# A change to a kernel

A Trainium2 kernel in Tile. Each change is traced through the code before it is run; then its result is given, and at the end why.

## The inputs

The reference program's inputs, by name, type and shape:

~~~text
x: float32 [4, 8, 512, 512]
L0_conv_Wq: float32 [512, 512]
L0_conv_bnq_g: float32 [512]
L0_conv_bnq_b: float32 [512]
L0_conv_bnq_m: float32 [512]
L0_conv_bnq_v: float32 [512]
L0_conv_Wk: float32 [512, 512]
L0_conv_bnk_g: float32 [512]
L0_conv_bnk_b: float32 [512]
L0_conv_bnk_m: float32 [512]
L0_conv_bnk_v: float32 [512]
L0_conv_Wv: float32 [512, 512]
L0_conv_bnv_g: float32 [512]
L0_conv_bnv_b: float32 [512]
L0_conv_bnv_m: float32 [512]
L0_conv_bnv_v: float32 [512]
L0_conv_Wp: float32 [512, 512]
L0_conv_bnp_g: float32 [512]
L0_conv_bnp_b: float32 [512]
L0_conv_bnp_m: float32 [512]
L0_conv_bnp_v: float32 [512]
L0_conv_bias_table: float32 [1023, 8]
L0_conv_gate_scale: float32 [512]
L0_conv_gate_shift: float32 [512]
L1_conv_w: float32 [8, 1, 13, 13]
L2_conv_weight: float32 [8, 8, 3, 3]
L2_conv_bias: float32 [8]
L3_conv_weight: float32 [8, 8, 3, 3]
L3_conv_bias: float32 [8]
~~~

## The kernel

This version passes the check below. Parts that the changes do not touch are left out, as marked.

~~~python
import math
from contextlib import ExitStack
import numpy as np
import concourse.bass as bass
import concourse.tile as tile
from concourse import bass_isa, mybir
from concourse._compat import with_exitstack
from concourse.masks import make_identity
F32 = mybir.dt.float32
BF16 = mybir.dt.bfloat16
F16 = mybir.dt.float16
F32R = mybir.dt.float32r
# ... lines 13 to 15 left out
PSUM = bass.MemoryType.PSUM
P = 128
T, B, N, D, H = 4, 8, 512, 512, 8
DH = D // H
NC = N // P
SQ = 32
G = 4
PAIR = B // G
EPS = 1e-5
MAX_Q = 127.0
ROUND = 12582912.0
K1, R1 = 13, 6
PH, NV = 4, D // 4
W1_IN, W1_OUT = 28, 16
W1_N = N // W1_OUT
X1_R, X1_U = N + 2 * R1, (D + 2 * R1) // PH
SHIFTS = 4
# ... lines 33 to 62 stand in the diff
    slide = np.zeros((K1, PH, W1_IN + W1_OUT - 1, PH), np.float32)
    for d in range(K1):
        slide[d, np.arange(PH), W1_OUT - 1 + d, np.arange(PH)] = 1
    eye = np.zeros((P // PH, PH, SHIFTS, W1_OUT, PH), np.float32)
# ... lines 67 to 79 stand in the diff
    x_in = i["x"]
    x1d = [[tc.dram_tile([X1_R, PH * X1_U], F32, name=f"x1_{t}_{b}") for b in range(B)] for t in range(T)]
    x2d = [tc.dram_tile([N * B, D], F32, name=f"x2_{t}") for t in range(T)]
    const = ctx.enter_context(tc.tile_pool(name="const", bufs=1))
    small = ctx.enter_context(tc.tile_pool(name="small", bufs=2))
    n_c = i["c128"].shape[1] - SHIFTS * M1
    c128 = const.tile([P, n_c], F32, name="c128")
    nc.gpsimd.dma_start(c128, i["c128"][:, :n_c])
    at = 0
    def part(n):
# ... lines 90 to 97 stand in the diff
    avg = const.tile([P, P], F32, name="avg")
    nc.vector.memset(avg, 1.0 / n_half)
    avg_quarter = const.tile([P, P], F32, name="avg_quarter")
    nc.vector.memset(avg_quarter, 0.5 / n_half)
    avg_same = const.tile([P, P], F32, name="avg_same")
    neg_half = const.tile([P, 4 * G], F32, name="neg_half")
    nc.vector.memset(neg_half, -0.5)
    def group_steps(stats, n_groups, n, mask, weights, psum, name, n_each=D // 2, bufs=2):
        mean, m2 = stats[:, :, :, 1], stats[:, :, :, 2]
        gs = [P, n_groups]
        buf = small.tile([P, n_groups, n], F32, tag="gbuf", name=f"gbuf_{name}")
        part_sum = small.tile(gs, F32, tag="gsum", name=f"gsum_{name}")
        m = small.tile(gs, F32, tag=f"gmean_{bufs}", name=f"gmean_{name}", bufs=bufs)
        r = small.tile(gs, F32, tag=f"grstd_{bufs}", name=f"grstd_{name}", bufs=bufs)
        masks = mask.unsqueeze(1).to_broadcast([P, n_groups, n]) if mask is not None else None
        def over_partitions(src):
            nc.vector.tensor_reduce(part_sum, src, AX.X, ALU.add)
            yield
            ps = psum.tile(gs, F32, tag="misc", name=f"gps_{name}")
            nc.tensor.matmul(ps, lhsT=weights, rhs=part_sum, start=True, stop=True)
            yield
            return ps
        if mask is None:
            nc.vector.tensor_copy(m, (yield from over_partitions(mean)))
        else:
            nc.vector.tensor_mul(buf, mean, masks)
            nc.vector.tensor_copy(m, (yield from over_partitions(buf)))
        nc.vector.tensor_sub(buf, mean, m.unsqueeze(2).to_broadcast([P, n_groups, n]))
        nc.vector.tensor_mul(buf, buf, buf)
        nc.vector.scalar_tensor_tensor(
            buf, m2, 1.0 / n_each, buf, op0=ALU.mult, op1=ALU.add
        )
        if mask is not None:
            nc.vector.tensor_mul(buf, buf, masks)
        nc.vector.tensor_scalar_add(r, (yield from over_partitions(buf)), EPS)
        nc.gpsimd.tensor_tensor(r, r, neg_half[:, :n_groups], op=ALU.pow)
        return m, r
    def group_stats(*args, **kwargs):
        steps = group_steps(*args, **kwargs)
        while True:
            try:
                next(steps)
            except StopIteration as end:
# ... lines 141 to 147 stand in the diff
        m, r = group_stats(
            st1[g].rearrange("p t b c k (h z) -> p t (b c k h) z", z=3), T, PAIR * NC * 4, None,
            avg_quarter, psum, f"x1_{g}", n_each=D // 4,
        )
        nc.vector.tensor_copy(r1[:, g, :], r)
# ... lines 153 to 158 stand in the diff
        )
    nc.vector.tensor_scalar_mul(avg_same, same, 1.0 / n_half)
# ... lines 161 to 177 stand in the diff
        layer1.group(0)
        for g in range(1, G):
            if g == 1:
                with ExitStack() as behind:
# ... lines 182 to 194 stand in the diff
):
    nc = tc.nc
    half_scale = 0.5 / math.sqrt(D)
    ps_mm = s.enter_context(tc.tile_pool(name="ps_mm", bufs=4, space=PSUM))
    ps_b = s.enter_context(tc.tile_pool(name="ps_b", bufs=2, space=PSUM))
    ps_1 = s.enter_context(tc.tile_pool(name="ps_1", bufs=1, space=PSUM))
    wpool = s.enter_context(tc.tile_pool(name="w0", bufs=1))
    n_x1 = W1_N * X1_U
    wv = shared.tile([P, NC * D], F32, tag="v", name="w_v")
    wkq = shared.tile([P, max(2 * NC * D, n_x1)], F32, tag="kq", name="w_kq")
    wT = {
        n: w.rearrange("p (c d) -> p c d", c=NC)
        for n, w in (("v", wv), ("k", wkq[:, : NC * D]), ("q", wkq[:, NC * D : 2 * NC * D]))
    }
    eye = shared.tile([K1_P, SHIFTS, M1], F32, name="eye")
    c_twice = {n: wpool.tile([P, D], F32, name=f"c2_{n}") for n in "vkp"}
    toep = [wpool.tile([P, H, NC * P + N - P], BF16, name=f"toep_{j}") for j in range(3)]
    wpT = [wpool.tile([P, NC, D], F32R, name=f"wp_{j}") for j in range(2)]
    cols = wpool.tile([P, len(COLS), NC], F32, name="cols")
    a_half = wpool.tile([P, 4, NC], F32, name="a_half")
    c_half = wpool.tile([P, 4, NC], F32, name="c_half")
    xp = s.enter_context(tc.tile_pool(name="x0", bufs=6))
    xqp = s.enter_context(tc.tile_pool(name="xq0", bufs=1))
    small0 = s.enter_context(tc.tile_pool(name="s0", bufs=4))
    x1p = s.enter_context(tc.tile_pool(name="x1p", bufs=2))
    state = s.enter_context(tc.tile_pool(name="state", bufs=1))
    work = s.enter_context(tc.tile_pool(name="work", bufs=1))
    def load_weights(n, engine):
        rows = i[f"wT_{n}"].rearrange("(q c a) e -> q a c e", c=NC, a=SQ)
        for q in range(P // SQ):
            engine.dma_start(wT[n][q * SQ : (q + 1) * SQ], rows[q])
    nc.scalar.dma_start(cols.rearrange("p a b -> p (a b)"), i["cols"])
    bn = cols[:, :16, :].rearrange("p (n s) c -> p n s c", s=4)
    def batch_norms():
        neg_half = wpool.tile([P, 4, NC], F32, name="nh0")
# ... lines 230 to 235 left out
        nc.vector.scalar_tensor_tensor(
            c, bn[:, :3, 2, :], -1.0, a_half[:, :3, :], op0=ALU.mult, op1=ALU.mult
        )
        op = nc.vector.scalar_tensor_tensor(
            c, bn[:, :3, 1, :], 0.5, c, op0=ALU.mult, op1=ALU.add
        )
        return op.ins
    def as_rows_of(cols):
        n = cols.shape[1]
        ps = ps_mm.tile([n, P], F32, tag="mm", name="ps_rows")
        nc.tensor.transpose(ps, cols, ident)
        rows = wpool.tile([4 * NC, P], F32, tag="rows", name="rows", bufs=2)
        nc.scalar.copy(rows[:n], ps)
        return rows[:n]
    def along_free(rows, j):
        n = rows.shape[0]
        ps = ps_mm.tile([P, D], F32, tag="mm", name="ps_free")
        for c in range(NC):
            at = NC * j + c
# ... lines 255 to 261 left out
    def prepare_in(n):
        j = "qkvp".index(n)
        scale = along_free(a_rows, j)
# ... lines 265 to 268 left out
    def split_bias():
        n_e = n_h // 3
        parts = tc.dram_tile([3, H * n_h], BF16, name="bias_parts")
        src = state.tile([3 * H, n_e], F32, tag="h_o", name="bias_table")
        nc.scalar.dma_start(src, bass.AP(i["table"].tensor, 0, [[n_e, 3 * H], [1, n_e]]))
        part = state.tile([3 * H, 3, n_e], BF16, tag="h_p", name="bias_part")
# ... lines 275 to 299 left out
    def prepare_out(wp32):
        gate_scale, gate_shift = cols[:, 16, :], cols[:, 17, :]
        shift = ps_1.tile([P, NC], F32, tag="misc", name="shift")
# ... lines 303 to 315 left out
        scale = work.tile([P, D], F32, tag="v", name="scale_p", bufs=3)
# ... lines 317 to 329 left out
    def load_x(b, t, name):
        got = []
        for c in range(NC):
            xt = xp.tile([P, D], F32, tag="x", name=f"{name}_{b}_{t}_{c}")
# ... lines 334 to 336 left out
    def load_quarters(b, t):
        xt = xqp.tile([P, N // SQ, P], F32, tag="xq", name=f"xq_{b}_{t}")
        rows = x_in[t, b].rearrange("(j s) (q f) -> q s j f", s=SQ, f=P)
# ... lines 340 to 342 left out
    def as_rows(xt):
        flat = xt.rearrange("p j f -> p (j f)")
# ... lines 345 to 372 left out
    def potential(ps, n, c, t):
        before = c_twice[n] if t == 0 else h_of[n][:, c, :]
# ... lines 375 to 395 left out
    def project_in(n, c, xn, got, t):
        ps = ps_mm.tile([P, D], F32, tag="mm", name="ps_in")
        cut = slice(c * P, (c + 1) * P)
        for k in range(NC):
            lhsT, rhs = (wT["q"][:, k, cut], xn[k]) if n == "q" else (xn[k][:, cut], wT[n][:, k, :])
            mm = nc.tensor.matmul(ps, lhsT=lhsT, rhs=rhs, start=k == 0, stop=k == NC - 1)
# ... lines 402 to 410 left out
        kv = ps_1.tile([P, NC, P], F32, tag="misc", name="ps_kv")
# ... lines 412 to 452 left out
    def project_out(so, c, xt, b, t):
        dst = x1d[t][b]
        last = D + 2 * R1 - 1
        ps = ps_mm.tile([P, D], F32, tag="mm", name="ps_out")
# ... lines 457 to 464 left out
        by_phase = xt.rearrange("p (v g) -> p g v", g=PH)
# ... lines 466 to 483 left out
        flat = x1.rearrange("p f u -> p (f u)")
        at = R1 + c * P
# ... lines 486 to 493 left out
    last = len(steps) - 1
    norms, xs, xns = {}, {}, {}
    potentials = []
    def statistics(g, t, pair, xt):
        key = g, t
# ... lines 499 to 503 left out
    def transpose(n, k):
        if n <= last:
            b, t = steps[n]
            if k == 0:
                m, r = norms[b // PAIR, t]
                flat = xs[n].rearrange("p j f -> p (j f)")
# ... lines 510 to 513 left out
    def load(n):
        if n <= last:
            xs[n] = load_quarters(*steps[n])
# ... lines 517 to 521 left out
    def start_layer1():
        band = shared.tile([K1_P, W1_OUT, B, SHIFTS, PH], F32, tag="v", name="band1")
# ... lines 524 to 542 left out
    first = []
    h_of = {n: state.tile([P, NC, N], F32, tag=f"h_{n}", name=f"h_{n}") for n in "vkq"}
    for n in range(-1, last + 1):
# ... lines 546 to 564 left out
        for a, name in enumerate("vkq"):
            for c in range(NC):
                if n + 1 <= last:
                    did = project_in(name, c, xns[n + 1], spikes, steps[n + 1][1])
# ... lines 569 to 595 left out
def bands1(tc, i, band1d, w_sum, eye, psum, state):
    nc = tc.nc
    n_s = SHIFTS * PH
    n_w, n_p = K1 + 2 * (PH - 1), K1 * PH
    scratch = state.tile([P, 2 * P + B * n_w + PH * n_p + B], F32, tag="h_p", name="bands1")
    at = 0
    def part(n_part, n):
        nonlocal at
        at += n
        return scratch[:n_part, at - n : at]
    zeros, band = part(K1_P, P), part(n_p, P)
    w1 = part(K1, B * n_w).rearrange("k (c d) -> k c d", c=B)
    c13 = part(K1, PH * n_p).rearrange("k (f j) -> k f j", f=PH)
    rows = part(K1, B)
# ... lines 610 to 613 left out
    taps = w1[:, :, PH - 1 : PH - 1 + K1]
# ... lines 615 to 621 left out
    ps = psum.tile([n_p, P], F32, tag="mm", name="ps_band")
# ... lines 623 to 629 left out
    row = W1_OUT * P
# ... lines 631 to 636 left out
    ps = psum.tile([P, B], F32, tag="mm", name="ps_sum")
    nc.tensor.matmul(ps, lhsT=zeros[:K1, :], rhs=rows, start=True, stop=True)
    nc.vector.tensor_copy(w_sum, ps)
def load_image(nc, xt, src):
    row, n_half = PH * X1_U, W1_N // 2
# ... lines 642 to 649 left out
def image_bands(nc, bt, band, b, r, eye):
    for z in range(SHIFTS):
        split = [x.rearrange("p (r o) -> p r o", o=PH) for x in (bt[:, z, :], eye[:, z, :])]
# ... lines 653 to 655 left out
class Layer1:
    def __init__(
        self, s, tc, x1d, x2d, avg, group_steps, r1, mr1, st2, m2, r2, most, w_sum, head, ps_1, pool
    ):
        nc = tc.nc
        self.__dict__.update(
            nc=nc, x1d=x1d, x2d=x2d, avg=avg, group_steps=group_steps, r1=r1, mr1=mr1, st2=st2, m2=m2,
            r2=r2, most=most, ps_1=ps_1, w_sum=w_sum,
# ... lines 664 to 670 left out
    def image(self, g, b, t, off):
# ... lines 672 to 674 left out
        if (b, t) == (0, 0):
            xt, bt = self.head
        else:
            xt = self.xp.tile([K1_P, W1_N, X1_U], F32, tag="x", name=f"x1_{b}_{t}")
# ... lines 679 to 682 left out
        for a in range(n_half // N_PS1):
            ps = self.ps_c.tile([P, N_PS1 * NV], F32, tag="conv", name="ps_conv1")
            for z in range(SHIFTS):
                for q in range(2):
                    w0 = q * n_half + a * N_PS1
                    mm = nc.tensor.matmul(
# ... lines 689 to 695 left out
            at = b % PAIR
            nc.vector.bn_stats(self.st2[:, t, b, a, :], xo[:, a, :])
            for end, op in ((hi, ALU.max), (lo, ALU.min)):
                args = end[:, t, at, a : a + 1], xo[:, a, :], AX.X, op
                if (b, t, a) == (B - 1, T - 1, n_half // N_PS1 - 1):
                    self.last_ends.append(args)
                else:
                    op = nc.vector.tensor_reduce(*args)
        if (b, t) == (0, 0):
            self.started = mm.ins, op.ins
        dst = self.x2d[t]
        for q in range(2):
            for f in range(PH):
                engine = nc.gpsimd if f % 2 else nc.scalar
                engine.dma_start(
                    bass.AP(
                        dst.tensor, dst.offset + (q * n_half * W1_OUT * B + b) * D + f * NV,
                        [[B * D, W1_OUT], [W1_OUT * B * D, n_half], [1, NV]],
                    ),
                    xo[q * M1 + f : (q + 1) * M1 : PH, :, :].rearrange("p a (w v) -> p (a w) v", v=NV),
                )
    def group(self, g):
        nc = self.nc
        n_a = W1_N // 2 // N_PS1
        self.ends[g] = [
            self.bp.tile([P, T, PAIR, n_a], F32, tag=name, name=f"{name}_{g}") for name in ("hi", "lo")
        ]
        for b in range(g * PAIR, (g + 1) * PAIR):
            off = self.bp.tile([P, T], F32, tag="off", name=f"off_{b}")
            nc.vector.tensor_scalar(
                off, self.mr1[:, g, :], self.w_sum[:, b : b + 1], -1.0, op0=ALU.mult, op1=ALU.mult
            )
            for t in range(T):
                self.image(g, b, t, off)
                if g > 0 and b % PAIR == 0 and t == 0:
                    self.next_norm(g - 1)
    def next_norm(self, g):
        nc = self.nc
        n_a = W1_N // 2 // N_PS1
        steps = self.group_steps(
            self.st2[:, :, g * PAIR : (g + 1) * PAIR].rearrange(
                "p t b k (h z) -> p t (b k h) z", z=3
            ),
            T, PAIR * n_a * 2, None, self.avg, self.ps_1, f"x2_{g}",
        )
        while True:
            try:
                next(steps)
                if g == G - 1 and self.last_ends:
                    nc.vector.tensor_reduce(*self.last_ends.pop(0))
                next(steps)
            except StopIteration as end:
                m, r = end.value
                break
        nc.vector.tensor_copy(self.m2[:, :, g], m)
        nc.vector.tensor_copy(self.r2[:, :, g], r)
        every = [P, T, PAIR * n_a]
        hi, lo = (x.rearrange("p t b a -> p t (b a)") for x in self.ends.pop(g))
        nc.vector.tensor_sub(hi, hi, m.unsqueeze(2).to_broadcast(every))
        nc.vector.tensor_sub(lo, m.unsqueeze(2).to_broadcast(every), lo)
# ... lines 756 to 809 stand in the diff
    nc.vector.tensor_reduce(sw, wall, AX.X, ALU.max, apply_absolute_value=True)
    nc.vector.reciprocal(sw, sw)
    nc.vector.tensor_scalar_mul(sw, sw, MAX_Q)
# ... lines 813 to 859 stand in the diff
    ps_2 = s.enter_context(pool("ps_q", 3, space=PSUM))
    ps_3 = s.enter_context(pool("ps_r", 4, space=PSUM))
    wpool = s.enter_context(pool("w2", 2))
    one = wpool.tile([P, 1], F32, name="most_1")
    nc.vector.tensor_reduce(one, most, AX.X, ALU.max)
    ps = ps_1.tile([1, P], F32, tag="misc", name="ps_most")
    nc.tensor.transpose(ps, one, ident)
    top = wpool.tile([1, 1], F32, name="top")
    nc.vector.tensor_reduce(top, ps, AX.X, ALU.max)
    nc.vector.reciprocal(top, top)
    nc.vector.tensor_scalar_mul(top, top, MAX_Q)
    ones = wpool.tile([1, P], F32, name="ones_1")
    nc.vector.memset(ones, 1.0)
    ps = ps_1.tile([P, 1], F32, tag="misc", name="ps_top")
    nc.tensor.matmul(ps, lhsT=ones, rhs=top, start=True, stop=True)
    sx = wpool.tile([P, 1], F32, name="sx")
    nc.vector.tensor_copy(sx, ps)
    nc.vector.tensor_mul(w["inv"], sx, w["sw"])
    nc.vector.reciprocal(w["inv"], w["inv"])
    for mine, src in ((w["m"], m2), (w["r"], r2)):
        own = wpool.tile([P, T, G], F32, tag="own", name="own")
        nc.vector.tensor_mul(own, src, ind.unsqueeze(1).to_broadcast([P, T, G]))
        nc.vector.tensor_reduce(mine, own, AX.X, ALU.add)
    nc.vector.tensor_scalar_mul(w["r"], w["r"], sx)
# ... lines 884 to 988 stand in the diff
        ks = slice(ks.start, ks.stop, ks.step)
        total, squares = (w["sums"][t % 2][:, j, ks] for j in range(2))
        nc.vector.tensor_scalar_mul(total, total, 1.0 / D)
        for h in range(2):
            nc.vector.tensor_copy(st3[:, ks, 3 * h + 1], total)
        nc.vector.tensor_scalar(total, total, w["m"][:, t : t + 1], None, op0=ALU.subtract)
        nc.vector.tensor_mul(total, total, total)
        nc.vector.scalar_tensor_tensor(
            total, total, -1.0 * D, squares, op0=ALU.mult, op1=ALU.add
        )
        for h in range(2):
            nc.vector.tensor_scalar_mul(st3[:, ks, 3 * h + 2], total, 0.5)
# ... lines 1001 to 1095 stand in the diff
    from concourse.bass_utils import run_bass_kernel_spmd
    a = {k: np.asarray(v) for k, v in inputs.items()}
    c128, c13, c24 = shape_constants()
    taps = (2, 1, 3, 0)
    arrays = {
        "x": a["x"],
        **{f"wT_{n}": a[f"L0_conv_W{n}"].T for n in "qkvp"},
        "cols": np.stack([a[n] for n in COLS]).reshape(len(COLS), NC, P).transpose(2, 0, 1).reshape(P, -1),
        "table": a["L0_conv_bias_table"].T,
        "w1": a["L1_conv_w"][:, 0].transpose(1, 0, 2).reshape(K1, B * K1),
        "w2": a["L2_conv_weight"].transpose(taps).reshape(3 * B, 3 * B),
        "w3": a["L3_conv_weight"].transpose(taps).reshape(3 * B, 3 * B),
        "b2": np.tile(a["L2_conv_bias"], W2_ROWS)[:, None],
        "b3": np.tile(a["L3_conv_bias"], W2_ROWS)[:, None],
        "c128": c128,
        "c13": c13,
        "c24": c24,
    }
    arrays = {k: np.ascontiguousarray(v) for k, v in arrays.items()}
    nc = bacc.Bacc("TRN2", target_bir_lowering=False, num_devices=1)
    aps = {
        k: nc.dram_tensor(f"in_{k}", v.shape, F32, kind="ExternalInput").ap()
        for k, v in arrays.items()
    }
    out = nc.dram_tensor("out_0", (T, B, N, D), F32, kind="ExternalOutput").ap()
    with tile.TileContext(nc) as tc:
        network(tc, aps, out)
    got = run_bass_kernel_spmd(nc, [{f"in_{k}": v for k, v in arrays.items()}], core_ids=[0])
    return got.results[0]["out_0"]
~~~

## The check

Each version is built for the chip and then run in the instruction-level simulator with its race detector on. The run must end, and the outputs must be finite and agree with the reference within bounds. A version can fail by a data race, a semaphore race, a deadlock, NaN or inf, wrong values, a read of memory that it has not written, or a refusal by the build. The simulator fills memory that was never written with NaN and refuses most reads of bytes that still belong to an earlier tile. Tile gives a tile its slot at its first write; tiles of one tag take their slots in the order in which the code first writes them, while other ready work may be reordered; a deadlock over slots is found when the kernel is built. The race detector takes semaphore waits and drains, with what follows from them, as order. Queue order serves between TensorE's matmuls and transposes, except in the row-tile case below; on another engine it does not order a compute instruction's write after an earlier compute instruction's read, whatever the distance. It also counts as data races, when nothing orders them, two engines on one PSUM bank and 32-partition quadrant, reads included; two matmuls from different row tiles of one tiling mode into one bank and quadrant; and two Pool instructions in which different Q7 cores both read or both write the same 16 partitions, the cores being counted from each operand's start partition. A wait on an engine's compute instruction covers its earlier compute instructions. Most reads of SBUF or PSUM bytes last written under another tensor's name are refused, padding included.

## Change 1, to the kernel above

~~~diff
--- before.py
+++ after.py
@@ -33,30 +33,18 @@
 K1_P, M1 = W1_IN * PH, W1_OUT * PH
 N_PS1 = 4
 W2_ROWS = 16
-W_IN, W_STEP, W_ALL = 8, 6, 85
-N_PAIRS = (W_ALL + 3) // 4
-W2_N = 2 * N_PAIRS - 1
-HALF = P // 2
+OCT, QUAD = 8, 4
+HALF, QP = P // 2, P // 4
+W2_N = N // W2_ROWS
+N_PREP = W2_N // 2 + 1
+N_3 = W2_N // 2 + 1
 LAG = 3
-RING = 23 + LAG
-def place(q):
-    p, c = divmod(q, 4)
-    return p, c // 2, (c % 2) ^ (c // 2)
-def windows(k):
-    p, j = divmod(k, 2)
-    every = [(a, 4 * p + 2 * j + (a ^ j)) for a in range(2)]
-    return [(a, q) for a, q in every if q < W_ALL]
-def valid(q):
-    return 0 if q == 0 else 1, W_IN if q == W_ALL - 1 else W_IN - 1
+RING = W2_N + 2 * LAG + 5
 BN = [f"L0_conv_bn{n}_{s}" for n in "qkvp" for s in "gbmv"]
 COLS = BN + ["L0_conv_gate_scale", "L0_conv_gate_shift"]
 def shape_constants():
     p = np.arange(P)
     block = (p[:, None] // DH == p[None, :] // DH).astype(np.float32)
-    mask2 = np.zeros((2, W_IN, B, W2_N, 2), np.float32)
-    for k in range(W2_N):
-        for a, q in windows(k):
-            mask2[a, slice(*valid(q)), :, k] = 1
     group = p % B // PAIR
     ind = (group[:, None] == np.arange(G)).astype(np.float32)
     same = (group[:, None] == group[None, :]).astype(np.float32)
@@ -67,13 +55,19 @@
     for o in range(W1_OUT):
         for f in range(PH):
             eye[o + R1, (f + R1) % PH, (f + R1) // PH, o, f] = 1
-    c128 = np.concatenate(
-        [block, same, ind, mask2.reshape(P, -1), eye.reshape(P, -1)], 1
-    )
-    c24 = np.zeros((3, B, 2 * W_IN + 1, B), np.float32)
-    for dy in range(3):
-        c24[dy, np.arange(B), W_IN - 1 + dy, np.arange(B)] = 1
-    return c128, slide.reshape(K1, -1), c24.reshape(3 * B, -1)
+    inside = (p // B != OCT - 1).astype(np.float32)[:, None]
+    c128 = np.concatenate([block, same, ind, inside, eye.reshape(P, -1)], 1)
+    def rows(n, first_out, slots):
+        into = np.zeros((3, B, 2, n, n, B), np.float32)
+        for o in range(n):
+            for k in range(2):
+                for i, row in enumerate(slots):
+                    dy = row + k * n - (o + first_out) + 1
+                    if 0 <= dy < 3:
+                        into[dy, np.arange(B), k, o, i, np.arange(B)] = 1
+        return into.reshape(3 * B, -1)
+    c24 = np.concatenate([rows(OCT, 0, [*range(OCT - 1), -1]), rows(QUAD, 1, range(QUAD))], 1)
+    return c128, slide.reshape(K1, -1), c24
 @with_exitstack
 def network(ctx: ExitStack, tc: tile.TileContext, i: dict, out: bass.AP):
     nc = tc.nc
@@ -90,8 +84,7 @@
         nonlocal at
         at += n
         return c128[:, at - n : at]
-    block, same, ind = part(P), part(P), part(G)
-    mask2 = part(W2_N * 2)
+    block, same, ind, inside = part(P), part(P), part(G), part(1)
     ident = const.tile([P, P], F32, name="ident")
     make_identity(nc, ident)
     n_half = PAIR * N * 2
@@ -141,7 +134,6 @@
                 return end.value
     r1 = const.tile([P, G, T], F32, name="r1")
     mr1 = const.tile([P, G, T], F32, name="mr1")
-    st1 = [const.tile([P, T, PAIR, NC, 2, 6], F32, name=f"st1_{g}") for g in range(G)]
     band1d = tc.dram_tile([K1_P, W1_OUT * B * SHIFTS * PH], F32, name="band1d")
     w_sum = const.tile([P, B], F32, name="w_sum")
     def norm1(g, psum):
@@ -153,6 +145,7 @@
         nc.vector.tensor_mul(mr1[:, g, :], m, r)
     first = ctx.enter_context(ExitStack())
     shared = first.enter_context(tc.tile_pool(name="shared", bufs=1))
+    st1 = [shared.tile([P, T, PAIR, NC, 2, 6], F32, name=f"st1_{g}") for g in range(G)]
     with ExitStack() as s:
         head = layer0(
             s, tc, i, x_in, x1d, ident, block, avg, group_stats, st1, norm1, band1d, r1, w_sum, shared
@@ -161,17 +154,19 @@
     def pool(name, bufs=1, **where):
         return tc.tile_pool(name=name, bufs=bufs, reuse_waits="tile", **where)
     late = ctx.enter_context(pool("late", side="right"))
-    st2 = late.tile([P, T, B, W1_N // 2 // N_PS1, 6], F32, name="st2")
     m2 = late.tile([P, T, G], F32, name="m2")
     r2 = late.tile([P, T, G], F32, name="r2")
     most = late.tile([P, G], F32, name="most")
     early = {
-        "x": ctx.enter_context(pool("x2", 9, side="right")),
+        "x": ctx.enter_context(pool("x2", 7, side="right")),
         "y": ctx.enter_context(pool("y2", 2, side="right")),
-        "o": ctx.enter_context(pool("o3", 10, side="right")),
+        "o": ctx.enter_context(pool("o3", 6, side="right")),
     }
     with ExitStack() as s:
         ps_1 = s.enter_context(pool("ps_2", space=PSUM))
+        st2 = s.enter_context(pool("st2")).tile(
+            [P, T, B, W1_N // 2 // N_PS1, 6], F32, name="st2"
+        )
         layer1 = Layer1(
             s, tc, x1d, x2d, avg, group_steps, r1, mr1, st2, m2, r2, most, w_sum, head, ps_1, pool
         )
@@ -182,13 +177,13 @@
                     for op in layer1.started:
                         behind.enter_context(tc.issue_after(op))
                     norm1(G - 1, ps_1)
-                    w23 = weights23(tc, i, late, early["y"], ps_1, ident)
+                    w23 = weights23(tc, i, late, early, ps_1, ident, inside)
             layer1.group(g)
         layer1.next_norm(G - 1)
     first.close()
     with ExitStack() as s:
         layers23(
-            s, tc, x2d, out, ident, ind, mask2, avg_same, group_steps, m2, r2, most, w23, early, pool
+            s, tc, x2d, out, ident, ind, avg_same, group_steps, m2, r2, most, w23, early, pool
         )
 def layer0(
     s, tc, i, x_in, x1d, ident, block, avg, group_stats, st1, norm1, band1d, r1, w_sum, shared
@@ -756,54 +751,52 @@
         nc.vector.tensor_tensor(hi, hi, lo, op=ALU.max)
         nc.vector.tensor_mul(hi, hi, r.unsqueeze(2).to_broadcast(every))
         nc.vector.tensor_reduce(self.most[:, g : g + 1], hi, AX.XY, ALU.max)
-def weights23(tc, i, pool, scratch, ps_1, ident):
+def weights23(tc, i, pool, early, ps_1, ident, inside):
     nc = tc.nc
     def col(name, n=1):
         return pool.tile([P, n], F32, name=name)
     n_taps = 3 * B
+    n2, n3 = 2 * OCT * HALF, 2 * QUAD * QP
     w = {}
-    parts = scratch.tile([P, 2, D], F32, tag="y", name="parts")
-    c24 = parts[:n_taps, 0, : i["c24"].shape[1]]
-    nc.scalar.dma_start(c24, i["c24"])
-    w2, w3, below = (parts[:n_taps, 1, j * n_taps : (j + 1) * n_taps] for j in range(3))
+    into = early["x"].tile([P, 2, D], F32, tag="x", name="into2")
+    into2 = into.rearrange("p n d -> p (n d)")[:n_taps, :n2]
+    nc.scalar.dma_start(into2, i["c24"][:, :n2])
+    parts = early["y"].tile([P, 2, D], F32, tag="y", name="parts")
+    into3 = parts[:n_taps, 0, :n3]
+    nc.scalar.dma_start(into3, i["c24"][:, n2 : n2 + n3])
+    w2, w3 = parts[:n_taps, 1, :n_taps], parts[:n_taps, 1, n_taps : 2 * n_taps + B]
     nc.scalar.dma_start(w2, i["w2"])
-    nc.scalar.dma_start(w3, i["w3"])
-    inner = parts[:, 1, P : P + 3 * HALF // 2].bitcast(BF16)
+    nc.scalar.dma_start(w3[:, :n_taps], i["w3"])
+    nc.vector.tensor_copy(w3[:, n_taps:], ident[:n_taps, B : 2 * B])
     w["b2"], b3 = col("b2"), col("b3")
     nc.scalar.dma_start(w["b2"], i["b2"])
     nc.scalar.dma_start(b3, i["b3"])
     w["b23"] = col("b23")
     nc.vector.tensor_add(w["b23"], w["b2"], b3)
-    def banded(taps, band, name, firsts):
-        for b, first in enumerate(firsts):
-            ps = ps_1.tile([P, W_IN, n_taps], F32, tag="misc", name=f"ps_{name}")
-            for row in range(W_IN):
-                at = (W_IN - first - row) * B
-                for a in range(2):
+    def banded(into, taps, n, band, name):
+        size, n_c = n * B, taps.shape[1]
+        for k in range(2):
+            ps = ps_1.tile([P, n, n_c], F32, tag="misc", name=f"ps_{name}")
+            for o in range(n):
+                at = (k * n + o) * size
+                for g in range(P // size):
                     nc.tensor.matmul(
-                        ps[a * HALF : (a + 1) * HALF, row, :], lhsT=c24[:, at : at + HALF],
+                        ps[g * size : (g + 1) * size, o, :], lhsT=into[:, at : at + size],
                         rhs=taps, start=True, stop=True,
                     )
-            for dx in range(3):
+            for x in range(n_c // B):
                 nc.vector.tensor_copy(
-                    band[:, b, dx, :].rearrange("p (r c) -> p r c", c=B),
-                    ps[:, :, dx * B : (dx + 1) * B],
-                )
-        return band
-    band3 = pool.tile([P, 2, 3, HALF], F32, name="band3")
-    w["band3"] = banded(w3, band3, "band3", (-1, 1))
-    w["sum3"] = pool.tile([P, 2, HALF], F32, name="sum3")
+                    band[:, k, x, :].rearrange("p (o c) -> p o c", c=B),
+                    ps[:, :, x * B : (x + 1) * B],
+                )
+    band3 = pool.tile([P, 2, 4, QP], F32, name="band3")
+    banded(into3, w3, QUAD, band3, "band3")
+    w["band3"] = band3[:, :, :3, :]
+    w["sum3"] = pool.tile([P, 2, QP], F32, name="sum3")
     nc.vector.tensor_add(w["sum3"], band3[:, :, 0, :], band3[:, :, 1, :])
     nc.vector.tensor_add(w["sum3"], w["sum3"], band3[:, :, 2, :])
-    w["eye3"] = pool.tile([P, 2, 3, HALF], F32, name="eye3")
-    nc.vector.memset(w["eye3"], 0.0)
-    nc.vector.tensor_add(
-        w["eye3"][:, 0, 1, B:], ident[:, : HALF - B], ident[:, HALF : P - B]
-    )
-    nc.vector.tensor_add(
-        w["eye3"][:, 1, 1, : HALF - B], ident[:, B:HALF], ident[:, HALF + B :]
-    )
-    wall = scratch.tile([P, 2, D], F32, tag="y", name="wall")
+    w["eye3"] = band3[:, :, 3, :]
+    wall = early["y"].tile([P, 2, D], F32, tag="y", name="wall")
     wall = wall.rearrange("p n d -> p (n d)")[:, : n_taps * n_taps]
     nc.scalar.dma_start(wall, bass.AP(i["w2"].tensor, 0, [[0, P], [1, n_taps * n_taps]]))
     w["sw"] = sw = col("sw")
@@ -813,47 +806,20 @@
     nc.vector.tensor_scalar_mul(w2, w2, sw[:n_taps])
     nc.vector.tensor_scalar(w2, w2, MAX_Q, -MAX_Q, op0=ALU.min, op1=ALU.max)
     nc.vector.tensor_scalar(w2, w2, ROUND, ROUND, op0=ALU.add, op1=ALU.subtract)
-    w["band2"] = band2 = pool.tile([P, 2, 3, P], BF16, name="band2")
-    nc.gpsimd.memset(band2, 0.0)
-    inner = banded(w2, inner.rearrange("p (b x m) -> p b x m", b=1, x=3), "inner2", (0,))
-    nc.vector.tensor_copy(below, w2)
-    nc.vector.memset(below[: 2 * B, :], 0.0)
-    ps = ps_1.tile([P, 2, n_taps], F32, tag="misc", name="ps_outer2")
-    for a in range(2):
-        half = slice(a * HALF, (a + 1) * HALF)
-        at = (W_IN - W_STEP) * B
-        nc.tensor.matmul(
-            ps[half, 0, :], lhsT=c24[:B, at : at + HALF], rhs=w2[:B, :], start=True, stop=True
-        )
-        at = (W_STEP + 1) * B
-        nc.tensor.matmul(
-            ps[half, 1, :], lhsT=c24[:, at : at + HALF], rhs=below, start=True, stop=True
-        )
-    for a in range(2):
-        half = slice(a * HALF, (a + 1) * HALF)
-        nc.vector.tensor_copy(
-            band2[half, :, :, half],
-            inner[half, 0, :, :].unsqueeze(1).to_broadcast([HALF, 2, 3, HALF]),
-        )
-        for j in range(2):
-            at = (1 - a) * HALF + (0 if j == a else HALF - B)
-            nc.vector.tensor_copy(
-                band2[half, j, :, at : at + B],
-                ps[half, 0 if j == a else 1, :].rearrange("p (x c) -> p x c", c=B),
-            )
+    w["band2"] = band2 = pool.tile([P, 3, 3, HALF], BF16, name="band2")
+    banded(into2, w2, OCT, band2, "band2")
+    nc.vector.tensor_scalar_mul(band2[:, 2], band2[:, 0], inside)
     w["xq"] = [pool.tile([P, 2, PH + 2, NV], BF16, name=f"xq_{j}") for j in range(3)]
     for xq in w["xq"]:
         nc.gpsimd.memset(xq, 0.0)
     w["st3"] = [pool.tile([P, W2_N, 6], F32, name=f"st3_{j}") for j in range(2)]
-    for st3 in w["st3"]:
-        nc.gpsimd.memset(st3, 0.0)
     w["sums"] = [pool.tile([P, 2, W2_N], F32, name=f"sums_{j}") for j in range(2)]
     w["inv"] = col("inv")
     w["m"], w["r"] = col("m_own", T), col("r_own", T)
     w["mr"] = col("mr_own", T)
     return w
 def layers23(
-    s, tc, x2d, out, ident, ind, mask2, avg_same, group_steps, m2, r2, most, w, early, pool
+    s, tc, x2d, out, ident, ind, avg_same, group_steps, m2, r2, most, w, early, pool
 ):
     nc = tc.nc
     ps_1 = s.enter_context(pool("ps_3", space=PSUM))
@@ -884,105 +850,138 @@
     nc.vector.scalar_tensor_tensor(
         w["mr"], w["m"], -1.0, w["r"], op0=ALU.mult, op1=ALU.mult
     )
-    x3 = s.enter_context(pool("x3")).tile([P, 2 * RING, D + 2], F32, name="x3")
-    def by_phase(x):
-        return x.rearrange("p (g v) -> p g v", g=PH)
-    def tiles(p):
-        return [k for k in (2 * p, 2 * p + 1) if k < W2_N]
-    def slot(t, p):
-        return 2 * ((t * N_PAIRS + p) % RING)
+    x3 = s.enter_context(pool("x3")).tile([P, RING, PH + 2, NV], F32, name="x3")
+    free, slots, edged = list(range(RING)), {}, set()
     ahead, ready = {}, {}
+    def rows_of(t, row, n, n_p):
+        src = x2d[t]
+        return bass.AP(
+            src.tensor, src.offset + row * B * D, [[D, n_p], [W2_ROWS * B * D, n], [1, D]]
+        )
     def load(t, p):
         ahead[t, p] = xt = early["x"].tile([P, 2, D], F32, tag="x", name=f"x2_{t}_{p}")
-        src = x2d[t]
-        first, second = (dict(windows(k)) for k in (2 * p, 2 * p + 1))
-        for a, q in first.items():
-            n = 2 if a in second else 1
-            step = second[a] - q if n == 2 else 1
+        first = 2 * p * W2_ROWS
+        if p == N_PREP - 1:
+            nc.sync.dma_start(xt[HALF - B : HALF, :1, :], rows_of(t, first - 1, 1, B))
+            return
+        if p == 0:
+            nc.gpsimd.memset(xt[QP:HALF, 0, :], 0.0)
+        for a in range(2):
+            end = (a + 1) * HALF
             nc.sync.dma_start(
-                xt[a * HALF : (a + 1) * HALF, :n, :],
-                bass.AP(
-                    src.tensor, src.offset + q * W_STEP * B * D,
-                    [[D, HALF], [step * W_STEP * B * D, n], [1, D]],
-                ),
+                xt[a * HALF : end - B, :, :], rows_of(t, first + a * OCT, 2, HALF - B)
             )
-    def tiles_apart(t, p, n):
-        return [slice(j, j + 1) for j in range(n)] if (t, p) == (0, 0) else [slice(0, n)]
+            j = 1 if p == 0 and a == 0 else 0
+            nc.sync.dma_start(
+                xt[end - B : end, j:, :],
+                rows_of(t, first + a * OCT - 1 + j * W2_ROWS, 2 - j, B),
+            )
+    def part_of(p):
+        return (slice(QP, HALF), slice(0, 1)) if p == N_PREP - 1 else (slice(0, P), slice(0, 2))
+    def tiles_apart(t, p):
+        tiles = part_of(p)[1]
+        return [slice(j, j + 1) for j in range(2)] if (t, p) == (0, 0) else [tiles]
     def normalise(t, p):
-        n, n_p = len(tiles(p)), HALF * len(windows(tiles(p)[-1]))
-        x = ahead.pop((t, p))[:n_p, :n, :]
+        own = part_of(p)[0]
+        x = ahead.pop((t, p))
         y = early["y"].tile([P, 2, D], F32, tag="y", name="y2")
-        for j in tiles_apart(t, p, n):
+        for j in tiles_apart(t, p):
             op = nc.scalar.activation(
-                y[:n_p, j, :], x[:, j, :], AF.Identity, bias=w["mr"][:n_p, t : t + 1],
-                scale=w["r"][:n_p, t : t + 1],
+                y[own, j, :], x[own, j, :], AF.Identity, bias=w["mr"][own, t : t + 1],
+                scale=w["r"][own, t : t + 1],
             )
-        ready[t, p] = x, y[:n_p, :n, :]
+        if p < N_PREP - 1:
+            for a in range(2):
+                end = (a + 1) * HALF
+                nc.scalar.dma_start(
+                    x[end - B : end, :, :],
+                    rows_of(t, 2 * p * W2_ROWS + (a + 1) * OCT - 1, 2, B),
+                )
+        ready[t, p] = x, y
         return op.ins
     def quantise(t, p):
         x, y = ready[t, p]
-        n_p, n, _ = y.shape
-        xq = w["xq"][(t * N_PAIRS + p) % 3][:n_p, :n]
-        for j in tiles_apart(t, p, n):
+        own, n = part_of(p)
+        xq = w["xq"][(t * N_PREP + p) % 3]
+        if p == N_PREP - 1:
+            nc.gpsimd.memset(xq[:QP, 0], 0.0)
+        for j in tiles_apart(t, p):
             op = nc.vector.tensor_scalar(
-                xq[:, j, 1 : PH + 1, :].rearrange("p n g v -> p n (g v)"), y[:, j, :], ROUND, ROUND,
-                op0=ALU.add, op1=ALU.subtract,
+                xq[own, j, 1 : PH + 1, :].rearrange("p n g v -> p n (g v)"), y[own, j, :], ROUND,
+                ROUND, op0=ALU.add, op1=ALU.subtract,
             )
-        nc.gpsimd.tensor_copy(xq[:, :, 0, 1:], xq[:, :, PH, : NV - 1])
-        nc.gpsimd.tensor_copy(xq[:, :, PH + 1, : NV - 1], xq[:, :, 1, 1:])
+        nc.gpsimd.tensor_copy(xq[own, n, 0, 1:], xq[own, n, PH, : NV - 1])
+        nc.gpsimd.tensor_copy(xq[own, n, PH + 1, : NV - 1], xq[own, n, 1, 1:])
         ready[t, p] = x, xq
         return op.ins
     def by_sums(t):
-        return range(0 if t == 0 else 1, W2_N - 1, 1 if t == 0 else 2)
+        return range(0 if t == 0 else 1, W2_N, 1 if t == 0 else 2)
+    open2, own_rows = {}, {}
+    def finish(mm, key):
+        if key in own_rows:
+            tc.add_manual_dep(
+                mm.ins, own_rows.pop(key).name,
+                mybir.DependencyInfo(mybir.DependencyClass.Sync, mybir.DependencyReason.DATA),
+                reason="rows",
+            )
+    def products2(t, k, dx, last):
+        halves = [slice(a * HALF, (a + 1) * HALF) for a in range(2)]
+        ps = open2[k]
+        for a, half in enumerate(halves):
+            kind, j, b = 0, k, a
+            if last:
+                kind, j, b = 1, k + a, 1 - a
+            elif k == 0 and a == 0:
+                kind = 2
+            xq = ready[t, j // 2][1]
+            mm = nc.tensor.matmul(
+                ps[half, :], lhsT=w["band2"][halves[b], kind, dx, :],
+                rhs=xq[halves[b], j % 2, dx : dx + PH, :],
+                start=dx == 0 and not last, stop=dx == 2 and last, skip_group_check=True,
+            )
+            if last:
+                finish(mm, (2, t, k))
+        if not last and dx == 2:
+            own_rows[2, t, k] = mm.ins
+        return mm.ins
     def layer2(t, p):
-        ks = tiles(p)
-        n_p = HALF * len(windows(ks[-1]))
-        x, xq = ready.pop((t, p))
-        s0 = slot(t, p)
+        for k in (2 * p, 2 * p + 1) if p < N_PREP - 1 else (W2_N,):
+            if k < W2_N:
+                open2[k] = ps_2.tile([P, D], F32, tag="conv2", name="ps_conv2")
+            for dx in range(3):
+                if k < W2_N:
+                    mm = products2(t, k, dx, False)
+                if k > 0:
+                    mm = products2(t, k - 1, dx, True)
+            if k > 0:
+                evict2(t, k - 1, open2.pop(k - 1))
+        if p > 0:
+            del ready[t, p - 1]
+        if p == N_PREP - 1:
+            del ready[t, p]
+        return mm
+    def evict2(t, k, ps):
+        x = ready[t, k // 2][0][:, k % 2, :]
+        slots[t, k] = free.pop(0)
+        own = x3[:, slots[t, k], :, :]
         st3 = w["st3"][t % 2]
-        for j, k in enumerate(ks):
-            ps = ps_2.tile([P, D], F32, tag="conv2", name="ps_conv2")
-            for dx in range(3):
-                mm = nc.tensor.matmul(
-                    ps[:n_p, :], lhsT=w["band2"][:n_p, j, dx, :n_p],
-                    rhs=xq[:, j, dx : dx + PH, :], start=dx == 0, stop=dx == 2,
-                )
-            own = x3[:n_p, s0 + j, 1 : D + 1]
-            sums = w["sums"][t % 2][:, :, k : k + 1]
-            summed = k in by_sums(t)
-            done["DVE"] = nc.vector.scalar_tensor_tensor(
-                own.rearrange("p (v g) -> p g v", g=PH), by_phase(ps[:n_p, :]), w["inv"][:n_p],
-                by_phase(x[:, j, :]), op0=ALU.mult, op1=ALU.add,
-                accum_out=sums[:, 0, :] if summed else None,
+        inner = own[:, 1 : PH + 1, :].rearrange("p g v -> p (g v)")
+        sums = w["sums"][t % 2][:, :, k : k + 1]
+        summed = k in by_sums(t)
+        done["DVE"] = nc.vector.scalar_tensor_tensor(
+            inner, ps, w["inv"], x, op0=ALU.mult, op1=ALU.add,
+            accum_out=sums[:, 0, :] if summed else None,
+        ).ins
+        if summed:
+            square = wpool.tile([P, D], BF16, tag="square", name="square")
+            done["ACT"] = nc.scalar.activation(
+                square, inner, AF.Square, bias=w["m"][:, t : t + 1], scale=-1.0,
+                accum_out=sums[:, 1, :],
             ).ins
-            if summed:
-                square = wpool.tile([P, D], BF16, tag="square", name="square")
-                done["ACT"] = nc.scalar.activation(
-                    square, own, AF.Square, bias=w["m"][:, t : t + 1], scale=-1.0,
-                    accum_out=sums[:, 1, :],
-                ).ins
-            else:
-                done["DVE"] = nc.vector.bn_stats(st3[:n_p, k, :], own).ins
-        return mm.ins
-    pairs = x3[:, :, 1 : D + 1].rearrange("p (n j) d -> p n j d", j=2)
-    def halos(t, p0, p1):
-        for c in (0, 2):
-            first = max(p0, 1) if c == 0 else p0
-            n = min(p1, (W_ALL - c + 3) // 4) - first
-            _, j, a = place(c)
-            before, j_b, a_b = place(c + 3)
-            for q0, q1, n_q in split(t, first, n, before - 1):
-                here = pairs[a * HALF : (a + 1) * HALF, q0 : q0 + n_q, j, :]
-                there = pairs[a_b * HALF : (a_b + 1) * HALF, q1 : q1 + n_q, j_b, :]
-                end = (W_IN - 1) * B
-                yield here[:B], there[W_STEP * B : (W_STEP + 1) * B]
-                yield there[end : end + B], here[B : 2 * B]
-    def split(t, p, n, back):
-        while n > 0:
-            q0, q1 = slot(t, p) // 2, slot(t, p + back) // 2
-            now = min(n, RING - q0, RING - q1)
-            yield q0, q1, now
-            n, p = n - now, p + now
+        else:
+            done["DVE"] = nc.vector.bn_stats(st3[:, k, :], inner).ins
+        nc.gpsimd.tensor_copy(own[:, 0, 1:], own[:, PH, : NV - 1])
+        nc.gpsimd.tensor_copy(own[:, PH + 1, : NV - 1], own[:, 1, 1:])
     def norm3(t):
         st3 = w["st3"][t % 2]
         ks = by_sums(t)
@@ -1001,95 +1000,142 @@
         st3 = st3.rearrange("p k (h z) -> p (k h) z", z=3)
         nc.vector.tensor_scalar_add(st3[:, :, 1], st3[:, :, 1], w["b2"])
         m, r = yield from group_steps(
-            st3.unsqueeze(1), 1, W2_N * 2, mask2, avg_same, ps_1, f"x3_{t}"
+            st3.unsqueeze(1), 1, W2_N * 2, None, avg_same, ps_1, f"x3_{t}"
         )
         zero = wpool.tile([P, 1], F32, tag="zero", name="zero")
         nc.vector.tensor_sub(zero, m, w["b2"])
-        band = wpool.tile([P, 2, 3, HALF], F32, tag="band", name="band_t")
-        nc.vector.scalar_tensor_tensor(
-            band, w["band3"], r, w["eye3"], op0=ALU.mult, op1=ALU.add
-        )
+        band = wpool.tile([P, 2, 3, QP], F32, tag="band", name="band_t")
+        nc.vector.tensor_scalar_mul(band, w["band3"], r)
+        nc.vector.tensor_add(band[:, :, 1, :], band[:, :, 1, :], w["eye3"])
         scaled = wpool.tile([P, 1], F32, tag="scaled", name="scaled")
         nc.vector.tensor_mul(scaled, zero, r)
         yield
+        pad = wpool.tile([P, PH + 2, NV], F32, tag="pad", name="pad")
+        nc.gpsimd.tensor_copy(
+            pad.rearrange("p g v -> p (g v)"), zero.to_broadcast([P, (PH + 2) * NV])
+        )
         ps = ps_1.tile([P, 1], F32, tag="misc", name="ps_const")
-        for a in range(2):
-            half = slice(a * HALF, (a + 1) * HALF)
-            nc.tensor.matmul(
-                ps[half, :], lhsT=w["sum3"][half, a, :], rhs=scaled[half, :], start=True, stop=True
-            )
+        for g in range(P // QP):
+            own = slice(g * QP, (g + 1) * QP)
+            for k in range(2):
+                nc.tensor.matmul(
+                    ps[own, :], lhsT=w["sum3"][own, k, :], rhs=scaled[own, :],
+                    start=k == 0, stop=k == 1,
+                )
         const = wpool.tile([P, 1], F32, tag="const", name="const")
         nc.vector.tensor_sub(const, w["b23"], ps)
-        norms[t] = zero, band, const
+        norms[t] = zero, band, const, pad
         yield
-    def layer3(t, p, zero, band, const):
-        ks = tiles(p)
-        s0 = slot(t, p)
-        n_p = HALF * len(windows(ks[-1]))
-        edge = x3[:n_p, s0 : s0 + len(ks), 0 : D + 2 : D + 1]
-        nc.gpsimd.tensor_copy(edge, zero[:n_p].unsqueeze(2).to_broadcast([n_p, len(ks), 2]))
-        ps = [ps_3.tile([P, D], F32, tag="conv3", name="ps_conv3") for _ in ks]
+    def banks3(i):
+        got, first_low = [], QUAD * (N_3 - 2) + 2
+        if i < N_3 - 1:
+            first = QUAD * (i - 1) + 2
+            got.append([(q, c) for c, q in enumerate(range(first, first + QUAD)) if q >= -1])
+        k = N_3 - 2 + i
+        got.append([(QUAD * k + c, c) for c in range(QUAD) if QUAD * k + c >= first_low])
+        return got
+    def quad_of(t, q):
+        k, g = divmod(q, QUAD)
+        if 0 <= k < W2_N:
+            return x3[g * QP : (g + 1) * QP, slots[t, k]], g
+        return norms[t][3][g * QP : (g + 1) * QP], g
+    def edge(t, i):
+        zero = norms[t][0]
+        for bank in banks3(i):
+            for q, _ in bank:
+                for k in (q // QUAD, (q + 1) // QUAD):
+                    if 0 <= k < W2_N and (t, k) not in edged:
+                        edged.add((t, k))
+                        flat = x3[:, slots[t, k]].rearrange("p g v -> p (g v)")
+                        n = (PH + 2) * NV
+                        nc.gpsimd.tensor_copy(flat[:, 0 : n : n - 1], zero.to_broadcast([P, 2]))
+    open3 = {}
+    def products3(n, dx, last):
+        t, i = divmod(n, N_3)
+        band = norms[t][1]
+        for ps, bank in zip(open3[n], banks3(i)):
+            for q, c in bank:
+                src, g = quad_of(t, q + last)
+                mm = nc.tensor.matmul(
+                    ps[c * QP : (c + 1) * QP, :],
+                    lhsT=band[g * QP : (g + 1) * QP, int(last), dx, :],
+                    rhs=src[:, dx : dx + PH, :],
+                    start=dx == 0 and not last, stop=dx == 2 and last, skip_group_check=True,
+                )
+                if last:
+                    finish(mm, (3, n))
+        if not last and dx == 2:
+            own_rows[3, n] = mm.ins
+        return mm.ins
+    def layer3(n):
+        t, i = divmod(n, N_3)
+        if n < T * N_3:
+            if i == 0:
+                edge(t, 0)
+            if i + 1 < N_3:
+                edge(t, i + 1)
+            open3[n] = [
+                ps_3.tile([P, D], F32, tag="conv3", name="ps_conv3") for _ in banks3(i)
+            ]
         for dx in range(3):
-            for j, k in enumerate(ks):
-                for a, q in windows(k):
-                    half = slice(a * HALF, (a + 1) * HALF)
-                    b = 1 if q == W_ALL - 1 else a ^ j
-                    mm = nc.tensor.matmul(
-                        ps[j][b * HALF : (b + 1) * HALF, :], lhsT=band[half, b, dx, :],
-                        rhs=x3[half, s0 + j, dx : dx + D],
-                        start=dx == 0, stop=dx == 2,
-                    )
-        for j, k in enumerate(ks):
-            q = 4 * p + 2 * j
-            used = slice(HALF if q == W_ALL - 1 else 0, P)
+            if n < T * N_3:
+                mm = products3(n, dx, False)
+            if n > 0:
+                mm = products3(n - 1, dx, True)
+        if n > 0:
+            evict3(*divmod(n - 1, N_3), open3.pop(n - 1))
+        return mm
+    def evict3(t, i, banks):
+        const = norms[t][2]
+        for ps, bank in zip(banks, banks3(i)):
             o = early["o"].tile([P, D], F32, tag="o", name="o3")
-            nc.scalar.activation(o[used], ps[j][used], AF.Identity, bias=const[used])
-            row, n = q * W_STEP + 1, 2 * W_STEP
-            at = 2 * B
-            if q == 0:
-                row, n, at = row - 1, n + 1, at - B
-            if q == W_ALL - 1:
-                n, at = W_STEP + 1, HALF
+            begin = bank[0][1] * QP
+            cuts = [(0, P)] if begin == 0 else [(begin, HALF), (HALF, P)] if begin < HALF else [(HALF, P)]
+            for a, b in cuts:
+                nc.scalar.activation(
+                    o[a:b].rearrange("p (v g) -> p v g", g=PH),
+                    ps[a:b].rearrange("p (g v) -> p v g", g=PH), AF.Identity, bias=const[a:b],
+                )
+            row = QUAD * bank[0][0] + 1
+            first = max(row, 0)
+            n = min(QUAD * bank[-1][0] + 1 + QUAD, N) - first
+            at = begin + (first - row) * B
             nc.sync.dma_start(
-                out[t, :, row : row + n, :].rearrange("c r w -> r c w"), o[at : at + n * B, :]
+                out[t, :, first : first + n, :].rearrange("c r w -> r c w"), o[at : at + n * B, :]
             )
-        return mm.ins
-    n_chunk = N_PAIRS // 2
-    copies, at_once = [], 0
-    n_all = T * N_PAIRS
+        middle = N_3 - 2
+        done_with = [middle + i] if i > 0 else []
+        if 0 < i <= middle:
+            done_with.append(i - 1)
+        if i == middle:
+            done_with.append(middle)
+        free.extend(slots.pop((t, k)) for k in done_with)
+    n_all = T * N_PREP
     norms, norm, done, behind = {}, iter(()), {}, ()
-    for n in range(n_all + N_PAIRS + LAG):
+    for n in range(n_all + N_3 + LAG + 1):
         if n < n_all:
             for m in range(6) if n == 0 else [n + 5]:
                 if m < n_all:
-                    load(*divmod(m, N_PAIRS))
+                    load(*divmod(m, N_PREP))
             with ExitStack() as order:
                 for op in done.values():
                     order.enter_context(tc.issue_after(op))
                 for m in range(3) if n == 0 else [n + 2]:
                     if m < n_all:
-                        first = normalise(*divmod(m, N_PAIRS))
+                        first = normalise(*divmod(m, N_PREP))
                 for m in range(2) if n == 0 else [n + 1]:
                     if m < n_all:
-                        then = quantise(*divmod(m, N_PAIRS))
+                        then = quantise(*divmod(m, N_PREP))
             with ExitStack() as order:
                 for op in (first, then, *behind):
                     order.enter_context(tc.issue_after(op))
-                did = layer2(*divmod(n, N_PAIRS))
+                did = layer2(*divmod(n, N_PREP))
         next(norm, None)
-        if n_chunk < n <= n_all + 3 and n % n_chunk == 3:
-            t, p = divmod(n - 3 - n_chunk, N_PAIRS)
-            copies = list(halos(t, p, p + n_chunk))
-            at_once = -(-len(copies) // (n_chunk - 2))
-        for _ in range(min(at_once, len(copies))):
-            engine = nc.sync if n < N_PAIRS else nc.gpsimd
-            engine.dma_start(*copies.pop(0))
-        if n >= N_PAIRS + LAG:
-            t, p = divmod(n - N_PAIRS - LAG, N_PAIRS)
+        if n >= N_3 + LAG:
             with tc.issue_after(did):
-                behind = (layer3(t, p, *norms[t]),)
-        if n < n_all and n % N_PAIRS == N_PAIRS - 1:
-            norm = norm3(n // N_PAIRS)
+                behind = (layer3(n - N_3 - LAG),)
+        if n < n_all and n % N_PREP == N_PREP - 1:
+            norm = norm3(n // N_PREP)
         next(norm, None)
 def kernel(**inputs):
     import concourse.bacc as bacc
~~~

### Trace

1. Diff in order.
 - Constants: windows of 16 rows (`W2_N` = 32), `N_PREP` = `N_3` = 17, `RING` = 32+6+5 = 43.
 - `c128` drops `mask2` and gains `inside`. `c24` becomes 24 x (1024+256).
 - `st1` moves to `shared`; `st2` moves to a left-side pool inside `s`.
 - Tag `x` goes from 9 to 7 buffers, tag `o` from 10 to 6.
 - `weights23` builds `band2` [P,3,3,64] and `band3` [P,2,4,32], and `into2` takes an `x` slot.
 - `x3` becomes [P,43,6,128] with slots from the list `free`.
 - `load`, `normalise`, `quantise`, `layer2` and `evict2` use 8-row halves.
 - `norm3` gains `pad`. `layer3` uses 4-row quads and two banks per step. Halo DMAs go.

2. Constants. `n_c` = 128+128+4+1 = 261, and the `part` calls take exactly that. `n2` = 2*8*64 = 1024 fills the [P,2,512] tile, and `n3` = 256 fits 512. `w3` is 32 columns wide; its last 8 come from `ident[:24, 8:16]`, one only on rows 8 to 15, which is dy = 1. That gives `band3[:, :, 3, :]`, the residual, and it is written before `w["eye3"]` is used. `w["band2"][:, 2]` is written by the product with `inside` before any matmul. The bands are sound.

3. Lifetimes. `st2` leaves with `s`; `layers23` takes only `m2`, `r2` and `most`. `st1` stays in `shared` until `first.close()`, after `norm1(G - 1)`. Neither move cuts a lifetime short.

4. SBUF in bytes per partition, padded to 32.
 - const: 1056+512+1536+64+64+64+32 = 3328.
 - small: 1024+64+64+64 = 1216, plus possible tags of other `bufs` in lines left out.
 - late: 14112, of which `xq` 9216, `st3` 1536, `band2` 1152, `band3` 1024.
 - early: 28672+8192+12288 = 49152.
 - `x3`: 43*3072 = 132096.
 - `w2` pool: `pad` 6144, `square` 2048, `band` 1536, `ones_1` 1024, others 512, together 11264.
 The sum is 211168. The Trainium skill's SBUF page puts usable space at about 208 KiB, 212992. It fits by about 1,700 bytes on the printed lines.

5. PSUM: `misc` 1, `conv2` 3, `conv3` 4 make 8 banks. `open2` holds k and k-1, two of three. `layer3` has n and n-1 open, at most two banks each, four of four. Those of n-1 go at `evict3` before n+1 takes new ones. No slot cycle.

6. Could `free.pop(0)` run dry? Layer 2 takes 1 slot at p=0, 2 for p=1..15, 1 at p=16: 32 by iteration 16. Iterations 17 to 22 bring 33, 35, 37, 39, 41, 43. At 22, `layer3(2)` evicts i=1 and frees (0,16) and (0,0), leaving 41. At n=36, i=15 frees three, leaving 38; n=39 reaches 43 again. The peak equals `RING`.

7. Row tiles. In `products2`, half a first receives products from row half a, then from row half 1-a, in one bank and quadrant. The Trainium skill's PSUM page says two TensorE writes from different row tiles there collide. `finish` adds a Sync dependency on `own_rows[2, t, k]`, the dx=2, a=1 product, and that wait covers earlier matmuls; the last products follow it in the written queue order. In `products3` the key (3, n) does so for both banks, since `mm` is the last own-row product. Only `start` at dx=0 clears bits, and the later products accumulate. On the written order this holds.

8. Buffers of tag `x`. At iteration n, tiles n-1 to n+5 are live: seven. At n=0, `into2` and loads 0 to 5 make seven, and load 6 takes over the slot of `into2`. No deadlock.

9. Who writes each byte that `normalise` reads? First trip, p=0: `memset(xt[QP:HALF, 0, :], 0.0)`; then DMAs fill partitions 0..55 and 64..119 for both windows, 120..127 for both, and 56..63 for window 1 only. Partitions 56..63 of window 0 keep the zeros. All 128 partitions are written. Middle trip, p=8: 0..55, 56..63, 64..119 and 120..127 are all loaded for both windows. Both are complete. The later reload of the last 8 partitions, from the ACT queue, follows the activation's read through Tile's dependency and places the residual row.

10. Last trip, p=16. `load` does only `nc.sync.dma_start(xt[HALF - B : HALF, :1, :], rows_of(t, first - 1, 1, B))` and returns. That writes partitions 56..63 of window 0 with row 511. The memset stands after the `return` and under `if p == 0`, so it does not run here.

11. What does `normalise(t, 16)` read? `part_of(16)` gives `(slice(QP, HALF), slice(0, 1))`, that is partitions 32..63, window 0. `tiles_apart` returns `slice(0, 1)`, so the activation reads `x[own, j, :]` with `own` = 32..63. Partitions 32..55, 24 partitions by 2048 bytes, have no writer in this tile.

12. Does anything else cover them? `ahead.pop((t, p))` is exactly the tile `load` made. The reload is guarded by `p < N_PREP - 1`. The memset in `quantise`, `xq[:QP, 0]`, covers partitions 0..31 of another buffer. In tag `x`, `into2` is number 0 and load 16 is number 17, so slot 3 of 7 under rotation; any slot was used by an earlier `x2` tile by then. The bytes therefore still belong to an earlier tile. Zero weights in `band2` kind 1 for those rows would mask the numbers, but the read itself comes before that.

13. Remaining places. `banks3(0)` gives quads -1, 0, 1 and 62, 63; `banks3(16)` gives 124..127, so rows 0..511 are all produced. At i=0 the ACT cuts are (32,64), (64,128), legal pieces. `quad_of` for q=-1 and 128 reads `pad`, written in `norm3` before use. `edge` fills the two corner elements of each slot, and the Pool copies fill the rest of the phase borders. `st3` is written in every field that `group_steps` reads: `bn_stats` for summed-out windows and `norm3` for `ks`. These hold.

14. Weighing. The narrowest accepted places are the space, about 1,700 bytes on the printed lines, and the row-tile order closed by `finish`. The read in step 11 happens on every schedule, first at iteration 14 when `normalise(0, 16)` runs, before any output is written. The forecast is a refused read in the simulator of partitions 32..55 of the tile `x2_0_16`.

Verdict before the run: it reads memory that it has not written, or goes out of bounds (chance of passing: 5 in 100).

### Result

The version failed with a data race.

~~~text
PsumBankConflict: PSUM bank conflict (core 0): PE WRITE(ps_conv2_16797) and the earlier PE WRITE(ps_conv2_16797) both use PSUM bank 1, partitions 0-31, and nothing orders them: the earlier instruction is PE instruction #11436 and engine PE is only synchronized with PE instructions through #11426. PSUM collision: two Tensor Engine matmuls from different row tiles (stationary operands at SBUF partitions 0 and 64, tiling mode 64x64) write the same PSUM bank quadrant (partitions 0-63 and 0-63) without ordering. The PE array runs different row tiles of one tiling mode concurrently; on trn2 this is NRT error 1004 (PSUM_COLLISION) at 4 or more fp32 columns per matmul and silently wrong sums at 1-2 columns.
Prior Instruction I-16802 :  PE Matmult wait:S[Pool_49]>=1345 out=[dt.float32@ps_conv2_16797_set:[[512, 64], [1, 512]]] in=[dt.bfloat16@xq_0_14919_set+256:[[1536, 64], [1, 512]], dt.bfloat16@band2_14877_set+512:[[576, 64], [1, 64]]] start_tensor_calc=False stop_tensor_calc=False tile_size=(64, 64) tile_position=(0, 0) ldweights=False 
Current Instruction I-16807 :  PE Matmult out=[dt.float32@ps_conv2_16797_set:[[512, 64], [1, 512]]] in=[dt.bfloat16@xq_0_14919_set+98304:[[1536, 64], [1, 512]], dt.bfloat16@band2_14877_set+37056:[[576, 64], [1, 64]]] start_tensor_calc=False stop_tensor_calc=False tile_size=(64, 64) tile_position=(64, 0) ldweights=False 
~~~

## Trying a fix

PE instruction #11436, I-16802, reads `xq` at +256 and `band2` at +512: window 0, kind 2, dx 2, row tile 0. I-16807 reads partition 64, kind 1, dx 0: the first `last` product into the same bank. It carries no wait, and PE is synchronised only through #11426. So the edge that `finish` records produced no semaphore wait; likely a TensorE pair stays in queue order. `products3` relies on the same edge across its 32-row tiles. A repair must supply a real wait or an explicit drain; tried here is a VectorE read of every written quadrant, after the own-row products and before the `last` ones. Separate PSUM tiles would exceed the eight full banks. Steps 10 to 12 of the trace also hold: `load` leaves partitions 32 to 55 unwritten at p=16, so the memset must precede the return.

~~~diff
--- before.py
+++ after.py
@@ -862,9 +862,9 @@
         ahead[t, p] = xt = early["x"].tile([P, 2, D], F32, tag="x", name=f"x2_{t}_{p}")
         first = 2 * p * W2_ROWS
+        if p in (0, N_PREP - 1):
+            nc.gpsimd.memset(xt[QP:HALF, 0, :], 0.0)
         if p == N_PREP - 1:
             nc.sync.dma_start(xt[HALF - B : HALF, :1, :], rows_of(t, first - 1, 1, B))
             return
-        if p == 0:
-            nc.gpsimd.memset(xt[QP:HALF, 0, :], 0.0)
         for a in range(2):
             end = (a + 1) * HALF
@@ -917,12 +917,11 @@
     def by_sums(t):
         return range(0 if t == 0 else 1, W2_N, 1 if t == 0 else 2)
-    open2, own_rows = {}, {}
-    def finish(mm, key):
-        if key in own_rows:
-            tc.add_manual_dep(
-                mm.ins, own_rows.pop(key).name,
-                mybir.DependencyInfo(mybir.DependencyClass.Sync, mybir.DependencyReason.DATA),
-                reason="rows",
-            )
+    open2 = {}
+    def cuts_of(begin):
+        return [(0, P)] if begin == 0 else [(begin, HALF), (HALF, P)] if begin < HALF else [(HALF, P)]
+    def settle(ps, begin):
+        tick = wpool.tile([P, 1], F32, tag="tick", name="tick")
+        for a, b in cuts_of(begin):
+            nc.vector.tensor_copy(tick[a:b], ps[a:b, :1])
     def products2(t, k, dx, last):
         halves = [slice(a * HALF, (a + 1) * HALF) for a in range(2)]
@@ -940,8 +939,6 @@
                 start=dx == 0 and not last, stop=dx == 2 and last, skip_group_check=True,
             )
-            if last:
-                finish(mm, (2, t, k))
         if not last and dx == 2:
-            own_rows[2, t, k] = mm.ins
+            settle(ps, 0)
         return mm.ins
     def layer2(t, p):
@@ -1063,8 +1060,7 @@
                     start=dx == 0 and not last, stop=dx == 2 and last, skip_group_check=True,
                 )
-                if last:
-                    finish(mm, (3, n))
         if not last and dx == 2:
-            own_rows[3, n] = mm.ins
+            for ps, bank in zip(open3[n], banks3(i)):
+                settle(ps, bank[0][1] * QP)
         return mm.ins
     def layer3(n):
@@ -1091,6 +1087,5 @@
             o = early["o"].tile([P, D], F32, tag="o", name="o3")
             begin = bank[0][1] * QP
-            cuts = [(0, P)] if begin == 0 else [(begin, HALF), (HALF, P)] if begin < HALF else [(HALF, P)]
-            for a, b in cuts:
+            for a, b in cuts_of(begin):
                 nc.scalar.activation(
                     o[a:b].rearrange("p (v g) -> p v g", g=PH),
~~~

Each `last` product overwrites bytes that the VectorE copy read, so it waits for VectorE, which waited for the own-row products; the detector takes that chain as order. The copies leave out the unused quadrants of the partial banks, and the accumulation bits stay. `tick` adds 64 bytes to 211168, inside about 208 KiB. The memset completes the p=16 tile. What remains is a later fault that the early stop hid, such as a Pool core conflict or wrong values. Chance of passing: 66 in 100.

The patched version passed the check.

The run confirms that a VectorE read between own-row and `last` products, in layer 2 and layer 3, satisfies the race detector; the patched version was not run on a chip. The patch cures the fault: PE must now wait for a finished read. It adds a VectorE copy per bank cut and a wait of PE on it; the rule asks for order between the two row tiles, and a VectorE read is one way to get it, not the only one. The memset hunk closes step 11, but no run tested it alone.

## Why change 1 failed

The rule is from the Trainium skill's PSUM page: two matmuls from different row tiles of one tiling mode that write one bank and quadrant need synchronisation between them. Before the change each output range got its sums from one row tile: layer 2 contracted `[:n_p]` from partition 0 at once, and layer 3 fed each output half from a single input half.

The PSUM page reports error 1004 for such writes at 4 or more columns; these have 512. A chip is exposed, though whether this pair overlaps in time is not run.

The trace in hindsight. Step 7 found the right place and closed it wrongly: "`finish` adds a Sync dependency on `own_rows[2, t, k]`". It took a recorded dependency for an emitted semaphore wait. Both ends are PE instructions, and no printed line shows a wait arising between them.

Step 14 ranked step 11 first. The message's pair belongs to k=0, likely t=0, ahead of iteration 14, where `normalise(0, 16)` is traced.

Steps 10 to 12 appear right about a second fault. The patched version does not have it, since `if p in (0, N_PREP - 1):` now puts the memset before the `return`. Its failure in the version before the patch was not run.

To carry over. When matmuls from two row tiles of one tiling mode write one PSUM bank and quadrant, accumulating or not, look for order that PE actually takes between them: a semaphore wait, direct or through another engine, or a drain. A manual dependency between two PE instructions is not proof of one.
